# Pacing of the indirect key/value gathers on the GPSIMD queue during the first edge pass

A Trainium2 kernel in raw Bass, reviewed for correctness before it was run.

## The reference

~~~python
import numpy as np
import jax
import jax.numpy as jnp
def _softmax(x, axis=-1):
    return jax.nn.softmax(x, axis=axis)
def _gelu(x):
    return jax.nn.gelu(x, approximate=True)
def _silu(x):
    return jax.nn.silu(x)
def _sigmoid(x):
    return jax.nn.sigmoid(x)
def _layernorm(x, axis=-1, eps=1e-05):
    m = jnp.mean(x, axis=axis, keepdims=True)
    v = jnp.var(x, axis=axis, keepdims=True)
    return (x - m) / jnp.sqrt(v + eps)
def _scatter_add(tgt, idx, src, axis=0):
    return tgt.at[idx].add(src)
def _segment_sum(src, seg, n):
    return jax.ops.segment_sum(src, seg, n)
kernel_name = 'mk_gnn_resnorm_d1_gnn_r8_0db782'
def setup_inputs(seed: int=0):
    np.random.seed(seed)
    _w = jnp.asarray
    def _rec_inputs():
        import jax
        import jax.numpy as jnp
        _gk = jax.random.key(seed)
        x = -0.0001006 + 1 * jax.random.normal(jax.random.fold_in(_gk, 1), (6250, 96), jnp.float32)
        src = jax.random.randint(jax.random.fold_in(_gk, 2), (100000,), 0, 6250, jnp.int32)
        dst = jax.random.randint(jax.random.fold_in(_gk, 3), (100000,), 0, 6250, jnp.int32)
        _o = jnp.argsort(dst, stable=True)
        src = src[_o]
        dst = dst[_o]
        edge_attr_96 = 5.93493e-05 + 1.00006 * jax.random.normal(jax.random.fold_in(_gk, 11), (100000, 96), jnp.float32)
        return (x, src, dst, edge_attr_96)
    x, src, dst, edge_attr_96 = _rec_inputs()
    def _L0_gnn_setup():
        import jax, jax.numpy as jnp
        import numpy as np
        N_NODES = 6250
        N_EDGES = 100000
        IN_DIM = 96
        NUM_HEADS = 8
        HEAD_DIM = IN_DIM // NUM_HEADS
        key = jax.random.key(seed)
        ks = jax.random.split(key, 11)
        s = 1.0 / np.sqrt(IN_DIM)
        return {'x': jax.random.normal(ks[0], (N_NODES, IN_DIM), dtype=jnp.float32), 'edge_index': jax.random.randint(ks[1], (2, N_EDGES), 0, N_NODES, dtype=jnp.int64), 'edge_attr': jax.random.normal(ks[2], (N_EDGES, IN_DIM), dtype=jnp.float32), 'Wq': jax.random.normal(ks[3], (IN_DIM, IN_DIM), dtype=jnp.float32) * s, 'bq': jax.random.normal(ks[4], (IN_DIM,), dtype=jnp.float32) * s, 'Wk': jax.random.normal(ks[5], (IN_DIM, IN_DIM), dtype=jnp.float32) * s, 'bk': jax.random.normal(ks[6], (IN_DIM,), dtype=jnp.float32) * s, 'We': jax.random.normal(ks[7], (IN_DIM, IN_DIM), dtype=jnp.float32) * s, 'be': jax.random.normal(ks[8], (IN_DIM,), dtype=jnp.float32) * s, 'Wv': jax.random.normal(ks[9], (IN_DIM, IN_DIM), dtype=jnp.float32) * s, 'bv': jax.random.normal(ks[10], (IN_DIM,), dtype=jnp.float32) * s}
    _L0_gnn_all = _L0_gnn_setup()
    _L0_gnn_in = {k: v for k, v in _L0_gnn_all.items() if k in ('Wq', 'bq', 'Wk', 'bk', 'We', 'be', 'Wv', 'bv')}
    del _L0_gnn_all
    return {'x': x, 'src': src, 'dst': dst, 'edge_attr_96': edge_attr_96, 'L0_gnn_Wq': _L0_gnn_in['Wq'], 'L0_gnn_bq': _L0_gnn_in['bq'], 'L0_gnn_Wk': _L0_gnn_in['Wk'], 'L0_gnn_bk': _L0_gnn_in['bk'], 'L0_gnn_We': _L0_gnn_in['We'], 'L0_gnn_be': _L0_gnn_in['be'], 'L0_gnn_Wv': _L0_gnn_in['Wv'], 'L0_gnn_bv': _L0_gnn_in['bv']}
def reference(x, src, dst, edge_attr_96, L0_gnn_Wq, L0_gnn_bq, L0_gnn_Wk, L0_gnn_bk, L0_gnn_We, L0_gnn_be, L0_gnn_Wv, L0_gnn_bv):
    import jax
    import jax.numpy as jnp
    def _L0_gnn_ref(x, edge_index, edge_attr, Wq, bq, Wk, bk, We, be, Wv, bv):
        import jax, jax.numpy as jnp
        import numpy as np
        N_NODES = 6250
        N_EDGES = 100000
        IN_DIM = 96
        NUM_HEADS = 8
        HEAD_DIM = IN_DIM // NUM_HEADS
        N = x.shape[0]
        H, D = (NUM_HEADS, HEAD_DIM)
        Q_h = (x @ Wq + bq).reshape(N, H, D)
        K_h = (x @ Wk + bk).reshape(N, H, D)
        V_h = (x @ Wv + bv).reshape(N, H, D)
        E = (edge_attr @ We + be).reshape(-1, H, D)
        src_idx = edge_index[0]
        dst_idx = edge_index[1]
        src = K_h[src_idx]
        dest = Q_h[dst_idx]
        score = src * dest / jnp.sqrt(jnp.asarray(D, x.dtype))
        score = score * E
        score = jnp.exp(jnp.clip(score.sum(-1, keepdims=True), -5.0, 5.0))
        msg = V_h[src_idx] * score
        wV = jax.ops.segment_sum(msg, dst_idx, num_segments=N)
        Z = jax.ops.segment_sum(score, dst_idx, num_segments=N)
        h_out = wV / (Z + 1e-06)
        return h_out.reshape(N, H * D)
    edge_index = jnp.stack([src, dst])
    x = _layernorm(x + _L0_gnn_ref(x, edge_index, edge_attr_96, L0_gnn_Wq, L0_gnn_bq, L0_gnn_Wk, L0_gnn_bk, L0_gnn_We, L0_gnn_be, L0_gnn_Wv, L0_gnn_bv), axis=-1)
    return x
_drawn_inputs = setup_inputs
def setup_inputs(seed=0):
    import zlib
    import numpy as np
    out = dict(_drawn_inputs(seed))
    spreads = {}
    factors = {}
    for name, (base, spread) in spreads.items():
        noise = np.random.default_rng([zlib.crc32(name.encode()), seed]).standard_normal(out[name].shape)
        drawn = base * np.exp(spread * noise) if base else spread * noise
        out[name] = jnp.asarray(drawn.astype(out[name].dtype))
    for name, factor in factors.items():
        out[name] = (out[name] * factor).astype(out[name].dtype)
    return out
~~~

## The kernel before

This version passed the check below.

Parts that the change does not touch are left out, as marked.

~~~python
import concourse.bass as bass
from concourse import mybir
from contextlib import ExitStack
P = 128
N = 6250
E = 100000
D = 96
H = 8
HD = D // H
DA = D + 1
T = 8
GE = T * P
NB = 96
TAIL_TILES = (8, 4, 2)
NG = NB + len(TAIL_TILES)
NW = -(-N // P)
NR = (NW + 1) * P
ML = D + H
EPS_Z = 1e-6
EPS_LN = 1e-5
U = 8
CLOSE = U
TURNS = NB // U
XG = 4
KV_CHUNKS = (4, 6, 10, 10, 8, 6, 4, 2)
Q_CHUNKS = (10, 10, 10, 10, 5, 5)
OT = NW
QB = 5
QW = 42
QR = 3 * QW
PW = 104
LEFT = 20
BG = 4
NBLK = NB // BG + 1
BC = 3
BW = BC * P
BT = 2 * BG
QRING = 4
NX = NR + 4 * P
BLOCK_STEPS = 11
BLOCK_PLACES = {(0, 1): 0, (0, 2): 1, (0, 3): 2, (0, 4): 3, (0, 5): 4, (1, 0): 5, (1, 1): 6, (2, 0): 7, (2, 1): 8, (2, 2): 9,
                (2, 3): 10, (2, 4): 11}
def chunked(sizes):
    return [(sum(sizes[:c]), size) for c, size in enumerate(sizes)]
def lap(r, k, ring):
    return (U // ring) * r + k // ring + 1
def gnn_program(nc, xT, ones, xrows, src, dst_group, dst_tile, eaT, w_node, w_edge, out):
    f32, bf16, i32 = mybir.dt.float32, mybir.dt.bfloat16, mybir.dt.int32
    ALU, ACT, AX = mybir.AluOpType, mybir.ActivationFunctionType, mybir.AxisListType
    kv_table = nc.dram_tensor("kv_table", (NR, 2 * D), f32, kind="Internal").ap()
    q_table = nc.dram_tensor("q_table", (NR, 3 * D), bf16, kind="Internal").ap()
    rel_table = nc.dram_tensor("rel_table", (NG, GE), bf16, kind="Internal").ap()
    range_table = nc.dram_tensor("range_table", (2, NG, 2), f32, kind="Internal").ap()
    acc_table = nc.dram_tensor("acc_table", (NR, ML), f32, kind="Internal").ap()
    ctx = ExitStack()
    with ctx:
        def sb(name, shape, dt):
            return ctx.enter_context(nc.sbuf_tensor(name, shape, dt))
        def ps(name, shape, dt):
            return ctx.enter_context(nc.psum_tensor(name, shape, dt))
        sems = []
        def sem(name):
            sems.append(ctx.enter_context(nc.semaphore(name)))
            return sems[-1]
        wn = sb("wn", [DA, 3 * D], f32)
        we = sb("we", [DA, D], f32)
        xt = sb("xt", [P, NR], f32)
        kv = sb("kv", [P, U, T, 2 * D], f32)
        kv_stage = kv[:].rearrange("p s t f -> p (s t) f")[:, 0:NR // P]
        q_parts = sb("q_parts", [P, NR // P, 3, D], bf16)
        shared = q_parts[:].rearrange("p t s d -> p (t s d)")
        rel = shared[:, 0:2 * BG * GE].rearrange("p (b e) -> p b e", b=2)
        pick = shared[:, 2 * BG * GE:2 * BG * GE + 2 * GE].rearrange("p (b e) -> p b e", b=2)
        blank = sb("blank", [P, BW], bf16)
        xg = sb("xg", [P, XG, T, D], f32)
        identity = sb("identity", [P, P], f32)
        dstg = sb("dstg", [NG, GE], i32)
        dstp = sb("dstp", [P, NG * T], i32)
        qe = sb("qe", [P, 2, GE], f32)
        dst_masked = qe[0:NG, 0]
        ranges = sb("ranges", [NG, 6], f32)
        ranges_all = sb("ranges_all", [P, 2, 2 * NG], f32)
        spans = sb("spans", [P, 2 * NG], f32)
        reach = sb("reach", [P, 2 * NG], f32)
        lead = sb("lead", [P, NG], f32)
        bases = sb("bases", [P, NBLK, BG], f32)
        carry = sb("carry", [P, NBLK], f32)
        carry_int = sb("carry_int", [P, NBLK], i32)
        block_int = sb("block_int", [P, NBLK], i32)
        qbase_int = sb("qbase_int", [P, 2 * NG], i32)
        third = sb("third", [P, 2], i32)
        query_id = sb("query_id", [P, 1], f32)
        checks = sb("checks", [P, 16], f32)
        left_int = sb("left_int", [P, 1], i32)
        window = sb("window", [P, 1], f32)
        rel_group = sb("rel_group", [NG, GE], bf16)
        rel_tile = sb("rel_tile", [P, NG * T], bf16)
        node_id = sb("node_id", [P, 1], f32)
        node_row = sb("node_row", [P, P], f32)
        idx = sb("idx", [P, NG * T], i32)
        ea = sb("ea", [DA, 2, 2 * GE], f32)
        qwin = sb("qwin", [P, QRING, 2, D], bf16)
        place = sb("place", [P, 2, T, PW], f32)
        q_rest = place[:].rearrange("p s t c -> p (s t c)")[:, 0:2 * QB * D].rearrange("p (b j d) -> p b j d", b=2, j=QB)
        qke = sb("qke", [P, T, D], f32)
        logit = sb("logit", [P, T * H], f32)
        clipped = sb("clipped", [P, 2, T * H], f32)
        msg = sb("msg", [P, 2, T, ML], f32)
        accT = sb("accT", [ML, 2, BW], f32)
        accs = sb("accs", [QW, ML], f32)
        xb = sb("xb", [P, 2, BC, D], f32)
        xlast = sb("xlast", [P, 1, D], f32)
        yb = sb("yb", [P, BC, D], f32)
        ob = sb("ob", [P, 2, BC, D], f32)
        rzb = sb("rzb", [P, 2, BC, H], f32)
        bn = sb("bn", [P, BC, 6], f32)
        stat = sb("stat", [P, BC, 2], f32)
        spread = sb("spread", [P, 6, BC], f32)
        psE = ps("psE", [P, 2, 512], f32)
        psQ = ps("psQ", [P, 2, 512], f32)
        psA = ps("psA", [P, 512], f32)
        psT = ps("psT", [P, 2, 512], f32)
        psI = ps("psI", [P, 512], f32)
        ps_ids = psI[:, 0:P]
        kv_banks = [psE[:, 0], psE[:, 1], psA[:], psT[:, 0]]
        turn_banks, conv_banks = [psE[:, 1], psT[:, 0], psQ[:, 0], psQ[:, 1]], [psA[:], psT[:, 1]]
        q_banks = [psQ[:, 0], psQ[:, 1], psT[:, 1], psE[:, 0]]
        w_in, we_in, dst_in, ones_in = sem("w_in"), sem("we_in"), sem("dst_in"), sem("ones_in")
        xt_in = [sem(f"xt_in{c}") for c in range(len(KV_CHUNKS))]
        ids_made, ids_up, zero_set = sem("ids_made"), sem("ids_up"), sem("zero_set")
        kv_mm, kv_up, kv_out = sem("kv_mm"), sem("kv_up"), sem("kv_out")
        q_mm, q_hi, q_r, q_mid, q_up = sem("q_mm"), sem("q_hi"), sem("q_r"), sem("q_mid"), sem("q_up")
        q_out = sem("q_out")
        range_up, range_out, range_in = sem("range_up"), sem("range_out"), sem("range_in")
        tables_chain, tables_up, rel_out = sem("tables_chain"), sem("tables_up"), sem("rel_out")
        idx_in, idx_rest_in = sem("idx_in"), sem("idx_rest_in")
        xg_in = [sem(f"xg_in{i}") for i in range(XG)]
        turned, turned_up, conv_mm, conv_up = sem("turned"), sem("turned_up"), sem("conv_mm"), sem("conv_up")
        kv_in = [sem(f"kv_in{i}") for i in range(U)]
        ea_in = [sem(f"ea_in{i}") for i in range(2)]
        rel_in = [sem(f"rel_in{i}") for i in range(2)]
        qwin_in = [sem(f"qwin_in{i}") for i in range(QRING)]
        block_up, block_turned = sem("block_up"), sem("block_turned")
        xb_in = [sem(f"xb_in{i}") for i in range(2)]
        xlast_in, ob_out = sem("xlast_in"), sem("ob_out")
        block_steps, block_root = sem("block_steps"), sem("block_root")
        stats_seen = sem("stats_seen")
        window_up, acc_out = sem("window_up"), sem("acc_out")
        e_done, q_done, sum_done = sem("e_done"), sem("q_done"), sem("sum_done")
        pick_done, place_done = sem("pick_done"), sem("place_done")
        e_up, qe_done, t_done = sem("e_up"), sem("qe_done"), sem("t_done")
        qke_done, logit_done = sem("qke_done"), sem("logit_done")
        clip_done, msg_done = sem("clip_done"), sem("msg_done")
# ... lines 154 to 157 left out
        def column(at):
            return max(0, sum(tiles(n) for n in range(at - at % BG, at)) * T - LEFT)
        def tiles(at):
            return TAIL_TILES[at - NB] if at >= NB else T
        def engine_turns(eng, body, unrolled):
            if unrolled:
# ... lines 164 to 173 left out
        def edge_pass(first):
# ... lines 175 to 182 left out
                return nc.values_load_multi_w_load_instructions(
                    qbase_int[0:1, bass.ds(2 * g, 2 * count)], engines=[sp.engine], min_val=0, max_val=NR - QW)[1]
            def load_windows(sp, slot, bases):
                for h in range(2):
                    sp.dma_start(qwin[0:QR, slot, h],
                                 q_table[bass.ds(bases[h], QW), :].rearrange("p (s d) -> (p s) d", s=3)
                                 ).then_inc(qwin_in[slot], 16)
            with nc.Block() as block:
                @block.sync
                def _(sp):
                    if first:
                        sp.dma_start(idx[:, 0:XG * T], src[:, 0:XG * T]).then_inc(idx_in, 16)
                        sp.dma_start(wn[:], w_node).then_inc(w_in, 16)
                        for c, (tile, size) in enumerate(chunked(KV_CHUNKS)):
                            cols = slice(tile * P, (tile + size) * P)
                            sp.dma_start(xt[0:D, cols], xT[:, cols]).then_inc(xt_in[c], 16)
                            if c == 0:
                                sp.dma_start(xt[D:DA, :], ones).then_inc(ones_in, 16)
                            if c == 1:
                                sp.dma_start(dstg[:], dst_group).then_inc(dst_in, 16)
                                sp.dma_start(dstp[:], dst_tile).then_inc(dst_in, 16)
                                sp.dma_start(idx[:, XG * T:], src[:, XG * T:]).then_inc(idx_rest_in, 16)
                        sp.dma_start(we[:], w_edge).then_inc(we_in, 16)
                        for s in range(2):
                            sp.dma_start(ea[D:DA, s], ones[:, 0:2 * GE]).then_inc(we_in, 16)
                        for c, (tile, size) in enumerate(chunked(KV_CHUNKS)):
                            sp.wait_ge(kv_up, (tile + size) // 2)
                            sp.dma_start(kv_table[tile * P:(tile + size) * P, :].rearrange("(p t) f -> p t f", p=P),
                                         kv_stage[:, tile:tile + size]).then_inc(kv_out, 16)
                            if c == 0:
                                sp.wait_ge(range_up, 1)
                                sp.dma_start(range_table.rearrange("m g h -> g m h"),
                                             ranges[:, 0:4].rearrange("g (m h) -> g m h", m=2)).then_inc(range_out, 16)
                            if c == 2:
                                sp.wait_ge(range_out, 16)
                                sp.dma_start(ranges_all[:].rearrange("p m c -> p (m c)"),
                                             range_table.rearrange("m g h -> (m g h)").unsqueeze(0)
                                             .broadcast_to([P, 4 * NG])).then_inc(range_in, 16)
                    sp.wait_ge(tables_up, 1)
                    sp.dma_start(rel_table, rel_group[:]).then_inc(rel_out, 16)
                    if first:
                        for c, (tile, size) in enumerate(chunked(Q_CHUNKS)):
                            if c == 2:
                                for p in range(2):
                                    load_ea(sp, p, p, 2)
                            sp.wait_ge(q_up, (tile + size) // QB)
                            sp.dma_start(q_table[tile * P:(tile + size) * P, :].rearrange("(p t) f -> p t f", p=P),
                                         q_parts[:, tile:tile + size].rearrange("p t s d -> p t (s d)")
                                         ).then_inc(q_out, 16)
                        sp.wait_ge(q_out, 16 * len(Q_CHUNKS))
                    else:
                        for p in range(2):
                            load_ea(sp, p, p, 2)
                    sp.wait_ge(rel_out, 16)
                    bases = window_rows(sp, 0, QRING)
                    load_windows(sp, 0, bases[0:2])
                    load_rel(sp, 0, 0, BG)
                    for g in range(1, QRING):
                        load_windows(sp, g, bases[2 * g:2 * g + 2])
                    load_rel(sp, 1, 1, BG)
                    def load_rows(q, half):
                        base = sp.value_load(block_int[0:1, bass.ds(q, 1)], min_val=0, max_val=NR - P)
                        sp.dma_start(xb[:, half].rearrange("p t d -> p (t d)"),
                                     xrows[bass.ds(base, BW), :].rearrange("(p t) d -> p (t d)", p=P)
                                     ).then_inc(xb_in[half], 16)
                    def store_rows(q, half, at):
                        base = sp.value_load(block_int[0:1, bass.ds(q, 1)], min_val=0, max_val=NR - P)
                        if at >= 3 * BG:
                            sp.wait_ge(ob_out, 16 * q)
                            sp.sem_inc(stores_begun, 1)
                        sp.wait_ge(fin_done, BC * q + BC)
                        sp.dma_start(out[bass.ds(base, BW), :].rearrange("(p t) d -> p (t d)", p=P),
                                     ob[:, half].rearrange("p t d -> p (t d)")).then_inc(ob_out, 16)
                    ahead = []
                    def loads(r, k, at):
                        if at >= NG:
                            return
                        g, j, q, half = U * r + k, at % BG, U // BG * r + k // BG, k // BG % 2
                        sp.wait_ge(q_done, g + 1)
                        sp.sem_inc(loads_begun, 1)
                        if j == 0 and at + QRING < NG:
                            ahead[:] = window_rows(sp, g + QRING, min(BG, NG - at - QRING))
                        if at + QRING < NG:
                            load_windows(sp, k % QRING, ahead[2 * j:2 * j + 2])
                        if at % 2 == 1 and at + 3 < NG:
                            load_ea(sp, U // 2 * r + (k + 3) // 2, (k + 3) // 2 % 2, min(2, NG - at - 3))
                        if j == BG - 1 and at + BG + 1 < NG:
                            load_rel(sp, q + 2, half, min(BG, NG - at - BG - 1))
                        if not first:
                            return
                        if j == 0 and at < NB:
                            if at >= 2 * BG:
                                sp.wait_ge(block_steps, BLOCK_STEPS * q - 2 * BLOCK_STEPS + 4)
                                sp.sem_inc(stores_begun, 1)
                            load_rows(q, half)
                        if j == 1 and at >= 2 * BG:
                            store_rows(q - 2, half, at)
                    engine_turns(sp, loads, first)
                    if first:
                        store_rows(NBLK - 2, (NBLK - 2) % 2, NG)
                        base = sp.value_load(block_int[0:1, bass.ds(NBLK - 1, 1)], min_val=0, max_val=NR - P)
                        sp.dma_start(xlast[:, 0], xrows[bass.ds(base, P), :]).then_inc(xlast_in, 16)
                        sp.wait_ge(ob_out, 16 * (NBLK - 1))
                        sp.wait_ge(fin_done, BC * (NBLK - 1) + 1)
                        sp.dma_start(out[bass.ds(base, P), :], ob[:, 0, 0]).then_inc(ob_out, 16)
                        sp.wait_ge(ob_out, 16 * NBLK)
                    else:
                        base = sp.value_load(block_int[0:1, bass.ds(0, 1)], min_val=0, max_val=NR - P)
                        sp.wait_ge(window_up, 1)
                        sp.dma_start(acc_table[bass.ds(base, QW), :], accs[:]).then_inc(acc_out, 16)
                        sp.wait_ge(acc_out, 16)
                @block.gpsimd
                def _(pool):
                    if first:
                        nc.gpsimd.iota(node_id[:], pattern=[[0, 1]], base=0, channel_multiplier=1,
                                       allow_small_or_imprecise_dtypes=True).then_inc(ids_made, 1)
                        nc.gpsimd.iota(node_row[:], pattern=[[1, P]], base=0, channel_multiplier=0,
                                       allow_small_or_imprecise_dtypes=True).then_inc(ids_made, 1)
                    def gathers(at):
                        if at >= U:
                            pool.wait_ge(msg_done, at - U + 1)
                        if first and at >= CLOSE:
                            pool.wait_ge(q_done, at - 1)
                        if first and at == 0:
                            pool.wait_ge(idx_in, 16)
                        if first and at == XG:
                            pool.wait_ge(idx_rest_in, 16)
                            pool.wait_ge(kv_out, 16 * len(KV_CHUNKS))
                        k = at % U
                        for t in range(tiles(at)):
                            sources = bass.IndirectOffsetOnAxis(ap=idx[:, at * T + t:at * T + t + 1], axis=0)
                            if first and at < XG:
                                pool.indirect_dma_start(xg[:, k, t], None, xrows, sources).then_inc(xg_in[k], 16)
                            else:
                                pool.indirect_dma_start(kv[:, k, t], None, kv_table, sources
                                                        ).then_inc(kv_in[k], 16)
                    for at in range(NG):
                        gathers(at)
                    for s in range(U):
                        groups = len(range(s, NG, U)) - (1 if first and s < XG else 0)
                        missing = (T - TAIL_TILES[s]) if s < len(TAIL_TILES) else 0
                        pool.wait_ge(kv_in[s], 16 * (T * groups - missing))
                    if first:
                        for s in range(XG):
                            pool.wait_ge(xg_in[s], 16 * T)
                    nc.gpsimd.dma_reset()
                @block.tensor
                def _(pe):
                    if first:
                        pe.wait_ge(w_in, 16)
                        pe.wait_ge(ones_in, 16)
                        for c, (tile, size) in enumerate(chunked(KV_CHUNKS)):
                            pe.wait_ge(xt_in[c], 16)
                            nodes = xt[0:DA, tile * P:(tile + size) * P].rearrange("d (p t) -> d t p", t=size)
                            for t in range(0, size, 2):
                                n = (tile + t) // 2
                                if n >= 4:
                                    pe.wait_ge(kv_up, n - 3)
                                for j in range(2):
                                    last = nc.tensor.matmul(kv_banks[n % 4][:, j * 2 * D:(j + 1) * 2 * D],
                                                            nodes[:, t + j], wn[:, 0:2 * D],
                                                            start=True, stop=True)
                                last.then_inc(kv_mm, 1)
                        pe.wait_ge(kv_up, NR // P // 2)
                        for tile, size in chunked(Q_CHUNKS):
                            nodes = xt[0:DA, tile * P:(tile + size) * P].rearrange("d (p t) -> d t p", t=size)
                            for t in range(0, size, QB):
                                n = (tile + t) // QB
                                if n >= 4:
                                    pe.wait_ge(q_r, n - 3)
                                for j in range(QB):
                                    last = nc.tensor.matmul(q_banks[n % 4][:, j * D:(j + 1) * D],
                                                            nodes[:, t + j], wn[:, 2 * D:3 * D],
                                                            start=True, stop=True)
                                last.then_inc(q_mm, 1)
                        pe.wait_ge(we_in, 48)
                        pe.wait_ge(q_r, NR // P // QB)
                    def to_edges(r, k, at):
                        g = U * r + k
                        spans_of = [(h, min(GE // 2, tiles(at) * P - h * GE // 2)) for h in range(-(-tiles(at) * 2 // T))]
                        pe.wait_ge(ea_in[k // 2 % 2], 16 * lap(r, k, 4))
                        if at >= 1:
                            pe.wait_ge(qe_done, g)
                        for h, size in spans_of:
                            edge = (k % 2) * GE + h * GE // 2
                            last = nc.tensor.matmul(
                                psE[0:D, h, 0:size], we[:], ea[:, k // 2 % 2, edge:edge + size], start=True, stop=True)
                        last.then_inc(e_done, 1)
                        pe.wait_ge(qwin_in[k % QRING], 32 * lap(r, k, QRING))
                        pe.wait_ge(pick_done, g + 1)
                        for h, size in spans_of:
                            last = nc.tensor.matmul(
                                psQ[0:D, h, 0:size], qwin[0:QR, k % QRING, h],
                                pick[0:QR, k % 2, h * GE // 2:h * GE // 2 + size], start=True, stop=True)
                        last.then_inc(q_done, 1)
                    def to_rows(r, k, at):
                        g = U * r + k
                        pe.wait_ge(qe_done, g + 1)
                        for t in range(tiles(at)):
                            last = nc.tensor.transpose(psT[:, t % 2, t // 2 * D:(t // 2 + 1) * D],
                                                       qe[0:D, k % 2, t * P:(t + 1) * P], identity[0:D, 0:D])
                        last.then_inc(t_done, 1)
                    def turn_block(q, half, chunks):
                        pe.wait_ge(block_up, q + 1)
                        nodes = accT[:, half, 0:chunks * P].rearrange("f (p t) -> f t p", t=chunks)
                        for t in range(chunks):
                            last = nc.tensor.transpose(psA[:, t * ML:(t + 1) * ML], nodes[:, t], identity[0:ML, 0:ML])
                        last.then_inc(block_turned, 1)
                    def carry_column(q):
                        return nc.values_load_multi_w_load_instructions(
                            carry_int[0:1, bass.ds(q, 1)], engines=[mybir.EngineType.PE],
                            min_val=0, max_val=BW - 1)[1][0]
                    def products(r, k, at):
                        g = U * r + k
                        if first and BG <= at < NG and at % BG == 0:
                            turn_block(U // BG * r + k // BG - 1, 1 - k // BG, BC)
                        if at + 1 < NG:
                            to_rows(r, k + 1, at + 1)
                        if at + 2 < NG:
                            to_edges(r, k + 2, at + 2)
                        if at < NG:
                            s = k % 2
                            if first and at % BG == 0:
                                if at >= BG:
                                    pe.wait_ge(block_steps, BLOCK_STEPS * (U // BG) * r + BLOCK_STEPS * (k // BG - 1) + 3)
                                nc.tensor.matmul(psA[0:ML, 0:BW], blank[:, 0:ML], blank[:], start=True, stop=False)
                                if at >= BG:
                                    nc.tensor.matmul(psA[0:ML, 0:1], identity[0:ML, 0:ML],
                                                     accT[:, 1 - k // BG, bass.ds(carry_column(U // BG * r + k // BG), 1)],
                                                     start=False, stop=False)
                            pe.wait_ge(msg_done, g + 1)
                            for t in range(tiles(at)):
                                if first:
                                    off = column(at)
                                    opens, closes = False, t == tiles(at) - 1 and (at % BG == BG - 1 or at == NG - 1)
                                else:
                                    off = 0
                                    opens, closes = at == 0 and t == 0, at == NG - 1 and t == tiles(at) - 1
                                last = nc.tensor.matmul(psA[0:ML, off:off + PW], msg[:, s, t], place[:, s, t],
                                                        start=opens, stop=closes)
                            last.then_inc(sum_done, 1)
                    if first:
                        pe.wait_ge(ids_up, 2)
                        for n in range(2 * XG):
                            pe.wait_ge(xg_in[n // 2], 16 * T)
                            if n >= 4:
                                pe.wait_ge(turned_up, n - 3)
                            for t in range(4):
                                last = nc.tensor.transpose(turn_banks[n % 4][0:D, t * P:(t + 1) * P],
                                                           xg[:, n // 2, 4 * (n % 2) + t], identity[:])
                            last.then_inc(turned, 1)
                        def convert(g):
                            turned_x = xt[0:DA, g * GE:(g + 1) * GE]
                            for b in range(T // 2):
                                n = T // 2 * g + b
                                if n >= 2:
                                    pe.wait_ge(conv_up, n - 1)
                                if b % 2 == 0:
                                    pe.wait_ge(turned_up, 2 * g + b // 2 + 1)
                                for j in range(2):
                                    last = nc.tensor.matmul(conv_banks[n % 2][:, j * 2 * D:(j + 1) * 2 * D],
                                                            turned_x[:, (2 * b + j) * P:(2 * b + j + 1) * P],
                                                            wn[:, 0:2 * D], start=True, stop=True)
                                last.then_inc(conv_mm, 1)
                        for g in range(XG - 1):
                            convert(g)
                        pe.wait_ge(turned_up, 2 * XG)
                    to_edges(0, 0, 0)
                    if first:
                        convert(XG - 1)
                        pe.wait_ge(conv_up, T // 2 * XG)
                    to_rows(0, 0, 0)
                    to_edges(0, 1, 1)
                    engine_turns(pe, products, first)
                    if first:
                        turn_block(NBLK - 1, 0, 1)
                    else:
                        pe.wait_ge(block_up, 1)
                        nc.tensor.transpose(psA[0:QW, 0:ML], accT[:, 0, 0:QW], identity[0:ML, 0:ML]
                                            ).then_inc(block_turned, 1)
                @block.scalar
                def _(act):
# ... lines 465 to 486 left out
                    if first:
                        for n in range(2 * XG):
                            act.wait_ge(turned, n + 1)
                            nc.scalar.activation(xt[0:D, n * 4 * P:(n + 1) * 4 * P], turn_banks[n % 4][0:D, :],
                                                 ACT.Copy).then_inc(turned_up, 1)
                        act.wait_ge(kv_out, 16 * len(KV_CHUNKS))
                        for n in range(T // 2 * XG):
                            act.wait_ge(conv_mm, n + 1)
                            nc.scalar.activation(
                                kv[:, 2 * n // T, 2 * n % T:2 * n % T + 2],
                                conv_banks[n % 2][:, 0:4 * D].rearrange("p (j f) -> p j f", j=2), ACT.Copy
                            ).then_inc(conv_up, 1)
                        act.wait_ge(conv_up, T // 2 * XG)
                    def block_rstd(q, count):
                        act.wait_ge(block_steps, BLOCK_STEPS * q + 7)
# ... lines 502 to 505 left out
                    def edges_up(r, k, at):
                        g = U * r + k
                        edges = tiles(at) * P
                        act.wait_ge(e_done, g + 1)
                        if at >= 2:
# ... lines 511 to 513 left out
                    def weights(r, k, at):
                        g = U * r + k
                        if first and BG <= at < NG and at % BG == 0:
                            act.wait_ge(sum_done, g)
                            nc.scalar.activation(accT[:, 1 - k // BG], psA[0:ML, 0:BW], ACT.Copy).then_inc(block_up, 1)
                        if at < NG:
                            act.wait_ge(clip_done, g + 1)
                            nt = tiles(at)
                            if at >= 2:
                                act.wait_ge(sum_done, g - 1)
# ... lines 524 to 526 left out
                        if at + 2 < NG:
                            edges_up(r, k + 2, at + 2)
                        if first and BG <= at < NG and at % BG == 1:
                            block_rstd(U // BG * r + k // BG - 1, BC)
                    for g in range(2):
                        edges_up(0, g, g)
                    engine_turns(act, weights, first)
                    if first:
                        act.wait_ge(sum_done, NG)
                        nc.scalar.activation(accT[:, 0, 0:P], psA[0:ML, 0:P], ACT.Copy).then_inc(block_up, 1)
                        block_rstd(NBLK - 1, 1)
                    else:
                        act.wait_ge(sum_done, NG)
                        nc.scalar.activation(accT[:, 0, 0:QW], psA[0:ML, 0:QW], ACT.Copy).then_inc(block_up, 1)
# ... lines 541 to 543 left out
                def _(dve):
# ... lines 545 to 549 left out
                    if first:
# ... lines 551 to 621 left out
                        link(nc.vector.tensor_tensor(
                            rel_tile[:].rearrange("p (g t) -> p g t", t=T),
                            dstp[:].rearrange("p (g t) -> p g t", t=T),
                            group_bases.unsqueeze(2).broadcast_to([P, NG, T]), ALU.subtract))
                    else:
                        link(nc.vector.tensor_scalar(window[:], window[:], float(QW), None, ALU.add))
                        nc.vector.tensor_copy(block_int[:, 0:1], window[:])
# ... lines 629 to 662 left out
                    def make_place(r, k, at):
                        g = U * r + k
                        nt = tiles(at)
                        if at >= 2:
                            dve.wait_ge(sum_done, g - 1)
# ... lines 668 to 671 left out
                    def make_qe(r, k, at):
                        g = U * r + k
                        edges = tiles(at) * P
                        dve.wait_ge(q_done, g + 1)
                        dve.wait_ge(e_up, g + 1)
# ... lines 677 to 679 left out
                    def block_step(n, q, half, count, rows_in, lap_of_rows):
# ... lines 681 to 695 left out
                        if n == 3:
                            dve.wait_ge(rows_in, 16 * lap_of_rows)
                            last = nc.vector.tensor_tensor(y, y, xb[:, half] if count == BC else xlast[:], ALU.add)
                        if n == 4:
                            for t in range(count):
# ... lines 701 to 720 left out
                        if n < BLOCK_STEPS:
                            last.then_inc(block_steps, 1)
                        else:
                            dve.wait_ge(block_steps, BLOCK_STEPS * q + BLOCK_STEPS)
                            for t in range(count):
                                nc.vector.tensor_scalar(ob[:, half, t], yb[:, t], stat[:, t, 0:1], spread[:, 5, t:t + 1],
                                                        ALU.subtract, ALU.mult).then_inc(fin_done, 1)
                    def arithmetic(r, k, at):
# ... lines 729 to 731 left out
                        s = k % 2
                        nt = tiles(at)
                        def between(place):
                            step = BLOCK_PLACES.get((at % BG, place))
                            if not first or at < BG or step is None:
                                return
                            if step == BLOCK_STEPS and at >= 3 * BG:
                                dve.wait_ge(ob_out, 16 * (U // BG) * r + 16 * (k // BG) - 32)
                            block_step(step, U // BG * r + k // BG - 1, 1 - k // BG, BC, xb_in[1 - k // BG], r + k // BG)
                        dve.wait_ge(t_done, g + 1)
                        if first and at < XG:
                            dve.wait_ge(conv_up, T // 2 * (k + 1))
                        else:
                            fills = r if first and k < XG else r + 1
                            dve.wait_ge(kv_in[k], 16 * (T * fills - (T - nt)))
                        by_bank = dict(b=2, t=nt // 2)
                        nc.vector.tensor_tensor(
# ... lines 749 to 849 left out
def kernel(x, src, dst, edge_attr_96, L0_gnn_Wq, L0_gnn_bq, L0_gnn_Wk, L0_gnn_bk, L0_gnn_We, L0_gnn_be,
# ... lines 851 to 865 left out
    for g in range(NG):
        held = min((TAIL_TILES[g - NB] if g >= NB else T) * P, E - first_edge)
        src_pad[g, :held] = src[first_edge:first_edge + held]
        dst_pad[g, :held] = dst[first_edge:first_edge + held]
# ... lines 870 to 883 left out
    args = [nc.dram_tensor(n, a.shape, mybir.dt.from_np(a.dtype), kind="ExternalInput").ap()
            for n, a in arrays.items()]
    out = nc.dram_tensor("out", (NX, D), mybir.dt.float32, kind="ExternalOutput").ap()
# ... lines 887 to 890 left out
~~~

## The change

The change limits how far the GPSIMD queue runs ahead with its indirect gathers in the first edge pass. From group `U` on, each gather is issued only once the gather `DEPTH` places earlier has landed, so about two are outstanding at a time and other DMA traffic is not queued behind a whole group. The earlier gather is identified by its group, by the number of earlier fills of that ring slot, and by its place in the group. The existing `kv_in` semaphores serve as the progress counters.

~~~diff
--- before.py
+++ after.py
@@ -19,8 +19,9 @@
 EPS_Z = 1e-6
 EPS_LN = 1e-5
 U = 8
 CLOSE = U
+DEPTH = 2
 TURNS = NB // U
 XG = 4
 KV_CHUNKS = (4, 6, 10, 10, 8, 6, 4, 2)
 Q_CHUNKS = (10, 10, 10, 10, 5, 5)
@@ -309,8 +310,13 @@
                             pool.wait_ge(idx_rest_in, 16)
                             pool.wait_ge(kv_out, 16 * len(KV_CHUNKS))
                         k = at % U
                         for t in range(tiles(at)):
+                            if first and at >= U:
+                                behind = at if t >= DEPTH else at - 1
+                                landed = t - DEPTH + 1 if t >= DEPTH else t - DEPTH + 1 + tiles(at - 1)
+                                laps = len(range(behind % U, behind, U)) - (1 if behind % U < XG else 0)
+                                pool.wait_ge(kv_in[behind % U], 16 * (T * laps + landed))
                             sources = bass.IndirectOffsetOnAxis(ap=idx[:, at * T + t:at * T + t + 1], axis=0)
                             if first and at < XG:
                                 pool.indirect_dma_start(xg[:, k, t], None, xrows, sources).then_inc(xg_in[k], 16)
                             else:
~~~

## The check

The check is the build for the chip, then a run in the instruction-level simulator with its race detector on. The run must end, and the outputs must be finite and agree with the reference within bounds. The ways it can end:

A. it passes
B. a data race: two accesses to the same memory (SBUF, PSUM or DRAM) that nothing orders, a PSUM bank conflict among them
C. a semaphore race: a wait that different increments can meet, or an increment or clear that is not ordered with a wait and can change what the wait sees
D. deadlock or hang: instructions wait on each other for ever, whether the build finds the cycle, the simulator stops, or the run times out
E. NaN or inf turns up in an output or on the way
F. wrong values: finite, but they differ from the reference by more than the check allows
G. a read of memory that was never written or still holds another tile's data, or an access out of bounds
H. the build refuses the kernel: no space, an operand or instruction that the hardware rules do not allow, or a check of the builder such as low-precision accumulation
I. the chip stops the program with an error

## The review, before the run

**Data in `kv`.** The gather destinations are unchanged. Reuse of a slot is still guarded by `pool.wait_ge(msg_done, at - U + 1)`. DVE still waits for the whole group with `dve.wait_ge(kv_in[k], 16 * (T * fills - (T - nt)))`. The new code only adds waits, so it opens no new data hazard.

**Arithmetic of the counts.**
- At `at`=8, t=0: `behind`=7, `laps`=0, `landed`=7, so `kv_in[7]` must reach 112.
- At t=1 the target is 128. At t=2, `behind`=8, and `laps` is 1-1=0 because group 0 went to `xg`, so `kv_in[0]` must reach 16.
- `behind`=12: `laps`=1, which is right because group 4 did fill `kv`.
- `at`=97, t=0: `laps`=11, `landed`=7, target 16*95.
- `at`=98, t=0: `behind`=97 holds 4 tiles, so `landed`=3 and the target is 16*91.

Every target is covered by gathers already issued.

**Deadlock.** Pool waits only on its own earlier gathers, and those need nothing further once issued. The `msg_done` and `q_done` waits are as before. No cycle appears.

**Shapes, space, numerics.** No operand, buffer or instruction type changes. `DEPTH` is a host constant. Values are the same as before.

**Which increments meet each new wait.** This is the least trusted place. All gathers of one group increment one semaphore, `.then_inc(kv_in[k], 16)`. Before the change, every wait on `kv_in` asked for everything issued on that semaphore so far, so only one set of increments could meet it.

The new `pool.wait_ge(kv_in[behind % U], 16 * (T * laps + landed))` usually asks for less than has been issued.
- `at`=8, t=0: all eight gathers of group 7 are issued with no pacing between them. The wait is for 112 out of a possible 128. Any seven gathers meet it, and so do fourteen engine completions from each of the eight.
- `at`=9, t=5: `laps`=0, `landed`=4, target 64, with gathers 0 to 4 issued and 80 reachable. Gather 4 can supply increments that gather 3 still owes.
- In general only t=1 is exact. For a full group, t=0 and t=2 to 7 leave one more gather in flight on the same semaphore. That is seven of eight waits, over groups 8 to 96.

The Trainium skill's "DMA: Bandwidth & Descriptors" says the increment of 16 is a sum over engines that finish independently. It also says that with two DMAs sharing a semaphore, an intermediate threshold can pass before the earlier one has landed. Issuing both from the one Pool queue does not order their completions. The wait therefore does not prove that the gather `DEPTH` places back has landed.

The pacing does not need that proof for data safety, but a check of semaphore waits looks at the wait itself.

The rest of the kernel avoids this pattern. `xt_in` has one semaphore per chunk, and `idx_in` is separate from `idx_rest_in`. `store_rows` issues `sp.wait_ge(ob_out, 16 * q)` before the next store, which keeps the DVE wait on `ob_out` exact. That care suggests the detector enforces the rule.

**What could still make it pass.** The detector might treat gathers of one software queue as completing in order. It might also ignore a wait that guards no data.

**Remaining risks.** `nc.gpsimd.dma_reset()` still follows full waits on every slot. The second pass is untouched because of `if first`.

Chances: A 0.24, B 0.02, C 0.69, D 0.02, E 0.005, F 0.01, G 0.005, H 0.005, I 0.005.

Forecast: C

## The result

The version failed with a semaphore race.

~~~text
SemaphoreRace: Pool (I-4182) waits for semaphore $147 kv_in7 >= 112, which can be met by Pool (I-4156) (incremented it to 16), Pool (I-4159) (incremented it to 32), Pool (I-4162) (incremented it to 48), Pool (I-4165) (incremented it to 64), Pool (I-4168) (incremented it to 80), Pool (I-4171) (incremented it to 96), Pool (I-4174) (incremented it to 112) and also by Pool (I-4159) (incremented it to 32), Pool (I-4162) (incremented it to 48), Pool (I-4165) (incremented it to 64), Pool (I-4168) (incremented it to 80), Pool (I-4171) (incremented it to 96), Pool (I-4174) (incremented it to 112), Pool (I-4177) (incremented it to 128): on hardware the wait may pass after either.
~~~

## The repair

A later version passed the same check. Against the failing version:

~~~diff
--- before.py
+++ after.py
@@ -14,19 +14,18 @@
 TAIL_TILES = (8, 4, 2)
 NG = NB + len(TAIL_TILES)
 NW = -(-N // P)
 NR = (NW + 1) * P
 ML = D + H
 EPS_Z = 1e-6
 EPS_LN = 1e-5
 U = 8
 CLOSE = U
-DEPTH = 2
 TURNS = NB // U
 XG = 4
 KV_CHUNKS = (4, 6, 10, 10, 8, 6, 4, 2)
 Q_CHUNKS = (10, 10, 10, 10, 5, 5)
 OT = NW
 QB = 5
 QW = 42
 QR = 3 * QW
 PW = 104
@@ -304,24 +303,23 @@
                             pool.wait_ge(msg_done, at - U + 1)
                         if first and at >= CLOSE:
                             pool.wait_ge(q_done, at - 1)
                         if first and at == 0:
                             pool.wait_ge(idx_in, 16)
                         if first and at == XG:
                             pool.wait_ge(idx_rest_in, 16)
                             pool.wait_ge(kv_out, 16 * len(KV_CHUNKS))
                         k = at % U
+                        if first and at >= U:
+                            behind = (at - 1) % U
+                            laps = len(range(behind, at, U)) - (1 if behind < XG else 0)
+                            pool.wait_ge(kv_in[behind], 16 * (T * laps - (T - tiles(at - 1))))
                         for t in range(tiles(at)):
-                            if first and at >= U:
-                                behind = at if t >= DEPTH else at - 1
-                                landed = t - DEPTH + 1 if t >= DEPTH else t - DEPTH + 1 + tiles(at - 1)
-                                laps = len(range(behind % U, behind, U)) - (1 if behind % U < XG else 0)
-                                pool.wait_ge(kv_in[behind % U], 16 * (T * laps + landed))
                             sources = bass.IndirectOffsetOnAxis(ap=idx[:, at * T + t:at * T + t + 1], axis=0)
                             if first and at < XG:
                                 pool.indirect_dma_start(xg[:, k, t], None, xrows, sources).then_inc(xg_in[k], 16)
                             else:
                                 pool.indirect_dma_start(kv[:, k, t], None, kv_table, sources
                                                         ).then_inc(kv_in[k], 16)
                     for at in range(NG):
                         gathers(at)
                     for s in range(U):
~~~

## Which parts matter

Each of these was run through the same check:

- only the part of the repair at lines 313 to 318 (from `for t in range(tiles(at)):`) of the failing version: passed the check

## Why

**The lines.** The fault lies in the per-gather wait, `pool.wait_ge(kv_in[behind % U], 16 * (T * laps + landed))`. It reads part-way values of a semaphore that every gather of a group increments through `.then_inc(kv_in[k], 16)`.

**The message counted out.** The first trip that reaches the wait is `at`=8, t=0. Since t < `DEPTH`, `behind` is 7. `landed` is 0 - 2 + 1 + 8 = 7. `laps` is `len(range(7, 7, 8))`, which is 0, and 7 is not below `XG`. The wait is therefore for `kv_in[7]` >= 16 * 7 = 112, the value in the message.

The eight increments named, I-4156 to I-4177 in steps of three, are the eight gathers of group 7, the first fill of that slot. All eight were issued before the wait, because groups below `U` carry no such wait, so the semaphore could climb to 128.

A wait for 112 needs only seven of the eight. The tool names two such sets: the first seven gathers, and the last seven, without I-4156. The code wants the gather two places back, which for t=0 is gather 6 of group 7. The wait proves neither that gather 6 has landed nor that any seven have landed whole, because nothing orders the completions of gathers issued one after another.

**How far it reaches.** In a full group only t=1 asks for everything issued on its semaphore. At t=0 the wait asks for seven of eight. At t=2 to 7 it asks for t - 1 gathers of the group when t have been issued. The same looseness therefore returns in every group from 8 on. The run shows only the first report, so the later ones are arithmetic, not run.

**The repair.** The per-gather wait is removed, and one wait is placed before the loop: `pool.wait_ge(kv_in[behind], 16 * (T * laps - (T - tiles(at - 1))))`.
- At `at`=8 it asks for 128 on `kv_in[7]`, all eight gathers of group 7.
- At `at`=9, `laps` is 2 - 1 = 1, so it asks for 128 on `kv_in[0]`, which is group 8's first fill of `kv`.
- At `at`=98, `laps` is 13 - 1 = 12 and group 97 has four tiles, so it asks for 16 * 92. That is again everything issued.

The next gathers on that semaphore belong to group `at + U - 1` and come later in Pool's own order, so no other increment can stand in. This cures the wait rather than hiding it. The price is coarser pacing: a whole group may be in flight where the failing version aimed at two gathers.

**What the part run decides.** The change at lines 313 to 318 passed by itself, so removing `DEPTH = 2` has no bearing on the result; without the old wait the constant is unused. The run does not part the removal of the old wait from the addition of the new one. The kernel before had neither wait and passed, so removing the old wait is what ends the race. The new wait restores pacing in a form the check accepts.

**Not settled.** No run tried pacing by single gathers in a sound form, such as one semaphore per outstanding gather (not run). Whether either pacing helps speed is not shown.

## On a chip

On a chip the wait could pass before the intended gather had landed, as the Trainium skill's "DMA: Bandwidth & Descriptors" says of DMAs in flight that share a semaphore. In the code shown no data hangs on it: slot reuse is held by `msg_done` and DVE waits for the whole group, so the harm would be looser pacing rather than wrong values. No chip run is shown.

## The review in hindsight

The review was right, and it worked out the very wait that the tool reported: "At `at`=8, t=0" with a target of 112 on `kv_in[7]`.

The deciding step was to ask of each new wait how much had already been issued on its semaphore, instead of only whether the target could be reached. The counts are all reachable and correct, so a check of reachability alone would have led to a pass. Comparing 112 with the 128 already issued showed that any seven of eight gathers meet the wait.

It also saw that the data in `kv` stays guarded, and it still did not let that excuse the wait. Its two ways out, that the detector might trust queue order or ignore a wait that guards no data, were both refuted by the run.

## What to carry to other kernels

When a wait is added on a semaphore that several DMAs increment, compare its target with the total that may have been issued on it by the time the wait passes. If more has been issued than the wait asks for, and neither the issuer nor the waiter was already ordered after the counted increments, different increments can meet it, and issue order on one queue does not settle which. Either wait for everything outstanding on that semaphore, with nothing more issued on it until the wait has passed, as the repair does, or until the issuer is ordered after those increments, as `store_rows` is by its own wait, or give each transfer in flight its own, as the Trainium skill's "DMA: Bandwidth & Descriptors" advises for each in-flight slot. This holds even for a wait that only paces and guards no data.
